# A change to a kernel

A Trainium2 kernel in raw Bass. Each change is traced through the code before it is run; then its result is given, and at the end why.

## The inputs

From the reference program:

~~~python
kernel_name = 'mk_macaron_d2_jaxref_r8_792da3'
~~~

The reference program's inputs, by name, type and shape:

~~~text
L0_attn_x: float32 [1, 2048, 128]
L0_attn_wq: float32 [128, 128]
L0_attn_wk: float32 [128, 128]
L0_attn_wv: float32 [128, 128]
L0_attn_wo: float32 [128, 128]
L0_attn_bo: float32 [128]
L0_ffn_Wr: float32 [8, 128]
L0_ffn_W1: float32 [8, 128, 512]
L0_ffn_b1: float32 [8, 512]
L0_ffn_Wo: float32 [512, 128]
L0_ffn_bo: float32 [128]
L0_ffn_gamma: float32 [128]
L0_ffn_beta: float32 [128]
L1_attn_W: float32 [384, 128]
L1_attn_b: float32 [384]
L1_ffn_W1: float32 [512, 128]
L1_ffn_b1: float32 [512]
L1_ffn_W2: float32 [128, 512]
L1_ffn_b2: float32 [128]
~~~

## The kernel

This version passes the check below. Parts that the changes do not touch are left out, as marked.

~~~python
from contextlib import ExitStack
import concourse.bass as bass
from concourse import mybir
F32 = mybir.dt.float32
BF16 = mybir.dt.bfloat16
F16 = mybir.dt.float16
I32 = mybir.dt.int32
ALU = mybir.AluOpType
ACT = mybir.ActivationFunctionType
AX = mybir.AxisListType
P = 128
T = 2048
D = 128
NB = T // P
CH = 512
NCH = T // CH
BPC = CH // P
H = 16
DH = D // H
G = 4
NG = H // G
# ... lines 22 to 24 left out
HT = HID // P
# ... lines 26 to 35 left out
SLOT = 32
COLS = P // SLOT
MAX_ROW = TERMS
MAX_PARTS = 2
MAX_UNIT = 16384.0
VW = 32
# ... lines 42 to 54 left out
def macaron_layers(nc, x_in, wq, wk, wv, wo, bo, wr, w1, b1, wo2, bo2, gamma, beta,
# ... lines 56 to 59 left out
    def sb(name, shape, dt=F32):
        if name not in buffers:
            buffers[name] = stack.enter_context(nc.sbuf_tensor(name, shape, dt))
        return buffers[name]
    def sem(name):
        names[0] += 1
        return stack.enter_context(nc.semaphore(f"{name}_{names[0]}"))
    with stack:
        blk = stack.enter_context(nc.Block())
        psum = stack.enter_context(nc.psum_tensor("psum", [P, 8, CH], F32))
        x_res = sb("x_res", [P, NB, D])
        ident = sb("ident", [P, P])
        ident_bf = sb("ident_bf", [P, P], BF16)
        later_keys = sb("later_keys", [P, P], BF16)
# ... lines 74 to 79 left out
        q_slots = sb("q_slots", [P, NG, T], F16)
        k_slots = sb("k_slots", [P, H, T], F16)
# ... lines 82 to 170 left out
        class Norms:
# ... lines 172 to 176 left out
            def begin(self, dve, own, scratch, chunk):
                if self.arrived and chunk in self.arrived:
                    lo = chunk * BPC
                    size = 1 if chunk == self.order[1] else BPC
                    for b in range(lo, lo + BPC, size):
                        rows = slice(b, b + size)
# ... lines 183 to 217 left out
        class Projection:
            V_BANK = 3
# ... lines 220 to 267 left out
            def low_parts(self, dve, n):
                for m in range(2):
                    dve.wait_ge(self.hi_ready, 2 * n + m + 1)
                    both, src = self.parts_of(n, m), self.qk_bank(n, m)
                    if self.biased:
                        dve.scalar_tensor_tensor(out=both[:, 1, :], in0=src, scalar=qk_bias[:, m:m + 1],
                                                 in1=both[:, 0, :], op0=ALU.add,
                                                 op1=ALU.subtract).then_inc(self.lo_ready, 1)
                    else:
                        dve.tensor_tensor(both[:, 1, :], src, both[:, 0, :], ALU.subtract).then_inc(self.lo_ready, 1)
            def values_out(self, dve, n):
# ... lines 279 to 281 left out
                src = psum[:, self.V_BANK, :].rearrange("p (b h d) -> p b h d", h=H, d=DH)
# ... lines 283 to 289 left out
        def expert_layer(first, order, given, norms, next_norms, released=None, following=None):
# ... lines 291 to 308 left out
            gelu_done, down_done, y_ready = sem("gelu_done"), sem("down_done"), sem("y_ready")
# ... lines 310 to 350 left out
            if first:
# ... lines 352 to 354 left out
                def _(sp):
# ... lines 356 to 362 left out
                    for dst, src in ((bo2_bc[:, :], row(bo2)),
# ... lines 364 to 371 left out
                        sp.dma_start(dst, src).then_inc(later_loaded, 16)
# ... lines 373 to 377 left out
                    sp.dma_start(slot_dram[0][:, :, TERMS, :],
                                 k_slots[:, 1, :]).then_inc(rest_rows_stored, 16)
                    sp.dma_start(slot_dram[1][:, MAX_PARTS:DH, TERMS, :],
                                 k_slots[0:H * (DH - MAX_PARTS), 1, :]).then_inc(rest_rows_stored, 16)
                    sp.dma_start(slot_dram[1][:, 0:MAX_PARTS, TERMS, :],
                                 k_slots[0:H * MAX_PARTS, 0, :]).then_inc(rest_rows_stored, 16)
                    zeros = k_slots[:, 2:2 + H // 2, :].rearrange("p h t -> p (h t)").bitcast(F32)
                    for half in range(2):
                        rows = slice(half * E * T // 2, (half + 1) * E * T // 2)
                        sp.dma_start(region_dram[rows, :].rearrange("(p r) d -> p (r d)", p=P),
# ... lines 388 to 392 left out
            def _(pe):
# ... lines 394 to 408 left out
                def choices(n):
                    pe.wait_ge(onehot_ready, n + 1)
                    bank = psum[0:NPART * E, PREP_BANK, 0:CH // 2].bitcast(BF16)
                    for i in range(BPC):
                        last = pe.transpose(bank[:, i * P:(i + 1) * P],
                                            onehot[:, n * BPC + i, :, :].rearrange("p r e -> p (r e)"), ident_bf[:, :])
                    last.then_inc(oht_psum, 1)
                def masks_of(k):
# ... lines 417 to 420 left out
                    for i in range(BPC):
                        last = pe.matmul(psum[:, MASK_BANKS + k % 2, i * P:(i + 1) * P],
                                         onehot[:, n * BPC + i, 0, e:e + 1].broadcast_to([P, P]), ident_bf[:, :],
                                         start=True, stop=True)
                    last.then_inc(mask_psum, 1)
                def expert(k):
# ... lines 427 to 430 left out
                    for t in range(HT):
                        if e == 0 and n >= 1:
                            pe.wait_ge(gelu_done, HT * (n - 1) + t + 1)
# ... lines 434 to 438 left out
                def biases(n):
                    pe.wait_ge(oht_ready, n + 1)
                    if first and n == 0:
                        pe.wait_ge(b1_moved, 16 * NPART)
                    for t in range(HT):
# ... lines 444 to 461 stand in the diff
                    pe.wait_ge(router_loaded, 32)
                    for t in range(HT):
                        pe.transpose(psum[:, 1, (t + 1) * E:(t + 2) * E], b1_in[:, t * P:(t + 1) * P], ident[0:E, 0:E])
                    pe.transpose(psum[:, 1, 0:E], wr_in, ident[0:E, 0:E]).then_inc(weights_on_pe, 1)
                    transposes(0)
# ... lines 467 to 539 left out
            def _(act):
# ... lines 541 to 554 left out
                def gelus(n):
                    for t in range(HT):
# ... lines 557 to 559 left out
                        act.activation(hidden[:, n % 2, t, :], psum[:, t, :], ACT.Gelu,
                                       scale=unscale[:, 0:1]).then_inc(gelu_done, 1)
# ... lines 562 to 585 left out
            def _(pool):
                if first:
                    pool.memset(ident[:, :], 0.0).then_inc(masks_zeroed, 1)
                    pool.memset(ident_bf[:, :], 0.0).then_inc(masks_zeroed, 1)
                    pool.memset(later_keys[:, :], 0.0).then_inc(masks_zeroed, 1)
                    pool.memset(ones_mat[:, :], 1.0).then_inc(masks_done, 1)
                    pool.wait_ge(masks_zeroed, 3)
                    pool.affine_select(out=ident[:, :], in_=ident[:, :], compare_op=ALU.not_equal, fill=1.0,
                                       base=0, pattern=[[-1, P]], channel_multiplier=1).then_inc(masks_done, 1)
                    pool.affine_select(out=ident_bf[:, :], in_=ident_bf[:, :], compare_op=ALU.not_equal, fill=1.0,
                                       base=0, pattern=[[-1, P]], channel_multiplier=1).then_inc(masks_done, 1)
                    pool.affine_select(out=later_keys[:, :], in_=later_keys[:, :], compare_op=ALU.is_ge, fill=NEG,
                                       base=0, pattern=[[1, P]], channel_multiplier=-1).then_inc(masks_done, 1)
                    pool.iota(rank[:, :], pattern=[[-1, E]], base=E, channel_multiplier=0,
# ... lines 600 to 605 left out
                    pool.iota(tile_rank[:, :], pattern=[[1, TILES]], base=0, channel_multiplier=0,
                              allow_small_or_imprecise_dtypes=True).then_inc(sorting_set, 1)
                    pool.iota(expert_no[:, :], pattern=[[0, 1]], base=0, channel_multiplier=1,
# ... lines 609 to 613 left out
                    pool.affine_select(out=earlier[:, :], in_=earlier[:, :], compare_op=ALU.is_gt, fill=0.0,
                                       base=0, pattern=[[1, P]], channel_multiplier=-1).then_inc(sorting_set, 1)
                    pool.iota(region_rows[0:1, :], pattern=[[T, E]], base=0, channel_multiplier=0,
# ... lines 617 to 619 left out
                for n in range(NCH):
# ... lines 621 to 626 left out
                    if first and n == 2:
                        for h in range(H):
                            pool.memset(k_slots[:, h, :].bitcast(I32), 0).then_inc(slots_set, 1)
                        pool.wait_ge(slots_set, H)
                        pool.memset(k_slots[0:H * MAX_PARTS, 0, :], MAX_UNIT).then_inc(slots_set, 1)
            @blk.vector
            def _(dve):
# ... lines 634 to 636 left out
                def rest_of_x(n):
                    dve.wait_ge(xhi_ready, n + 1)
                    dve.wait_ge(xnt_ready, n + 1)
                    dve.scalar_tensor_tensor(out=x_parts[:, n % 2, 1, :], in0=xn_t[:, n * CH:(n + 1) * CH], scalar=X_SCALE,
                                             in1=x_parts[:, n % 2, 0, :], op0=ALU.mult,
                                             op1=ALU.subtract).then_inc(xlo_ready, 1)
                def choose(n):
# ... lines 644 to 650 left out
                    own(dve.tensor_tensor(tied[:, :, :], logit[:, :, :], per_block(top[:, :]), ALU.is_ge))
# ... lines 652 to 665 left out
                def finish(n):
# ... lines 667 to 672 left out
                    norm_stats(dve, own, s2, y, lo, BPC)
                    norm_rstd(dve, own, s2, 1e-12, lo, BPC)
                    for b in range(lo, hi):
                        own(norm_apply(dve, s2, xn, y, b))
                    own.wait()
# ... lines 678 to 683 stand in the diff
                    dve.wait_ge(weights_on_pe, 1)
                    dve.tensor_copy(wr_t[:, :], psum[:, 1, 0:E]).then_inc(weights_on_dve, 1)
                    for half in range(2):
                        dve.wait_ge(w1_loaded[half], 16)
                        own(dve.tensor_reduce(wmax[:, half:half + 1], w1_in[:, half * E // 2:(half + 1) * E // 2, :],
# ... lines 689 to 710 left out
                def split_w1(e):
                    dve.wait_ge(w1_high, e + 1)
                    dve.scalar_tensor_tensor(out=w1_parts[:, e, 1, :], in0=w1_in[:, e, :], scalar=w1_scale[:, 0:1],
                                             in1=w1_parts[:, e, 0, :], op0=ALU.mult,
                                             op1=ALU.subtract).then_inc(w1_split, 1)
                def split_b1():
# ... lines 717 to 720 left out
                    own(dve.tensor_tensor(b1_rest, b1_in, b1_split[:, 0, :], ALU.subtract))
# ... lines 722 to 724 left out
                    dve.tensor_tensor(b1_split[:, 2, :], b1_rest, b1_split[:, 1, :],
                                      ALU.subtract).then_inc(b1_split_ready, 1)
                def other_weights_a():
# ... lines 728 to 732 left out
                    for m, src in ((0, fw1_in), (1, fw2_in)):
                        dve.tensor_reduce(abs_sum[:, m:m + 1], src, axis=AX.X, op=ALU.add,
                                          apply_absolute_value=True).then_inc(sums_ready, 1)
                def other_weights_b():
# ... lines 737 to 743 left out
                    for m, src in ((0, fw1_in), (1, fw2_in)):
                        own(dve.tensor_scalar(below[:, m, :], src, half_gamma[:, 1, m:m + 1], None, ALU.is_lt))
                        own.wait()
                        dve.scalar_tensor_tensor(out=tern[:, m, :], in0=src, scalar=half_gamma[:, 0, m:m + 1],
                                                 in1=below[:, m, :], op0=ALU.is_gt,
                                                 op1=ALU.subtract).then_inc(tern_ready, 1)
# ... lines 750 to 757 left out
                def qk_scales(part):
# ... lines 759 to 773 left out
                    else:
# ... lines 775 to 791 left out
                        for layer, w in ((0, w_qkv0), (1, w_qkv1)):
                            own(dve.tensor_scalar(w[:, 0:2, :], w[:, 0:2, :], qk_scale[:, layer:layer + 1], None,
# ... lines 794 to 805 left out
                for k in range(NCH * E):
# ... lines 807 to 821 left out
                        normalise(n + 1)
                    if e == 3 and n + 1 < NCH:
                        rest_of_x(n + 1)
                    if e == 4 and n + 1 < NCH:
                        choose(n + 1)
                    if e == 5 and n >= 1:
# ... lines 828 to 835 stand in the diff
                        other_weights_a()
                    if first and (n, e) == (1, 7):
                        other_weights_b()
                    if first and (n, e) == (2, 7):
                        other_weights_c()
                        qk_scales(0)
# ... lines 842 to 845 left out
        class DenseChunk:
            MASK_BANK, NX = 4, 4
            def __init__(self, chunk, early, place, norms):
# ... lines 849 to 853 left out
                self.cols = slice(2 * CH, 3 * CH)
                self.own_parts = parts[:, 6 * CH:8 * CH].rearrange("p (r t) -> p r t", r=2)
                self.x_mask = parts[:, 8 * CH:16 * CH].rearrange("p (k r t) -> p k r t", k=self.NX, r=2)
                self.mask_sb = q_slots[:, :, :].rearrange("p g t -> p (g t)")[
# ... lines 858 to 867 left out
            def turn_early(self, pe):
                for j, c in enumerate(self.early):
# ... lines 870 to 873 left out
            def copies(self, act, bank):
                act.activation(self.own_parts[:, 0, :], psum[:, bank, :], ACT.Copy, scale=X_SCALE).then_inc(self.hi_ready, 1)
                act.copy(xn_t[:, self.cols], psum[:, bank, :]).then_inc(self.turned_out, 1)
            def low_part(self, dve):
                dve.wait_ge(self.hi_ready, 1)
                dve.wait_ge(self.turned_out, 1)
                return dve.scalar_tensor_tensor(out=self.own_parts[:, 1, :], in0=xn_t[:, self.cols], scalar=X_SCALE,
                                                in1=self.own_parts[:, 0, :], op0=ALU.mult, op1=ALU.subtract)
            def logits(self, pe, bank):
                pe.wait_ge(self.turned_out, 1)
                for i in range(BPC):
                    last = pe.matmul(psum[:, bank, i * E:(i + 1) * E],
                                     xn_t[:, self.cols.start + i * P:self.cols.start + (i + 1) * P], wr_t[:, :],
                                     start=True, stop=True)
                return last
            def choose(self, dve, own, lo, n, copies):
# ... lines 890 to 895 left out
                own(dve.tensor_tensor(tied[:, 0:n, :], logit[:, 0:n, :], per_block(top[:, 0:n]), ALU.is_ge))
# ... lines 897 to 908 left out
            def mask_of(self, pe, e):
# ... lines 910 to 912 left out
                for i in range(BPC):
                    last = pe.matmul(psum[:, self.MASK_BANK, i * P:(i + 1) * P],
                                     self.onehot[:, self.place + i, 0, e:e + 1].broadcast_to([P, P]), ident_bf[:, :],
                                     start=True, stop=True)
                last.then_inc(self.mask_psum, 1)
            def masked(self, dve, e):
# ... lines 919 to 924 left out
        def sorting_expert_layer(dense_chunk, batches, norms, next_norms, features, released):
# ... lines 926 to 932 left out
            place_in = {c: n * BPC for n, c in enumerate(sorted_chunks + [dense])}
            turned_cols = {c: slice(n * CH, (n + 1) * CH) for c, n in zip(sorted_chunks, (3, 0, 1))}
            dense_rows = slice(dense * BPC, (dense + 1) * BPC)
# ... lines 936 to 942 left out
            before = sb("before", [P, E], BF16)
# ... lines 944 to 972 left out
            experts_done, gelu_done, down_done = sem("experts_done"), sem("gelu_done"), sem("down_done")
# ... lines 974 to 976 left out
            arrived[first_back] += [sem(f"rows_arrived{first_back}") for _ in range(BPC - 1)]
# ... lines 978 to 992 left out
            def _(pe):
# ... lines 994 to 998 left out
                def logits(chunks, bank):
                    pe.wait_ge(turned_out, TURN_ORDER.index(chunks[-1]) + 1)
                    for n, c in enumerate(chunks):
                        cols = turned_cols[c].start
# ... lines 1003 to 1067 left out
                def tiles(n):
# ... lines 1069 to 1073 left out
                    for t in range(HT):
                        pe.wait_ge(gelu_done, HT * n + t + 1)
# ... lines 1076 to 1085 left out
                def down(n):
                    pe.wait_ge(gelu_done, HT * (n + 1))
# ... lines 1088 to 1140 left out
            def _(act):
# ... lines 1142 to 1155 left out
                def gelu(n, t):
# ... lines 1157 to 1159 left out
                    act.activation(hidden[:, n % 2, t, :], psum[:, t, :], ACT.Gelu, scale=unscale[:, 0:1]).then_inc(gelu_done, 1)
# ... lines 1161 to 1184 left out
            def _(pool):
# ... lines 1186 to 1197 left out
                def add_beta(c):
                    rows = slice(c * BPC, (c + 1) * BPC)
# ... lines 1200 to 1236 left out
            def _(dve):
# ... lines 1238 to 1300 left out
                def low_part(n):
                    dve.wait_ge(hi_ready, n + 1)
                    dve.scalar_tensor_tensor(out=x_parts[:, n % XBUFS, 1, :], in0=psum[:, T_BANKS + n % 2, :], scalar=X_SCALE,
                                             in1=x_parts[:, n % XBUFS, 0, :], op0=ALU.mult,
                                             op1=ALU.subtract).then_inc(lo_ready, 1)
# ... lines 1306 to 1366 left out
            def _(sp):
# ... lines 1368 to 1426 left out
        def ternary_layer(features, given, norms, next_norms, released, following=None):
# ... lines 1428 to 1435 left out
            def _(pe):
# ... lines 1437 to 1476 left out
            def _(act):
# ... lines 1478 to 1495 left out
            def _(pool):
# ... lines 1497 to 1503 left out
            def _(dve):
# ... lines 1505 to 1547 left out
            def _(sp):
# ... lines 1549 to 1555 left out
        HALF = NG // 2
        STEPS = [(g, c) for c in range(NCH) for g in range(HALF)] + \
                [(g, c) for c in reversed(range(NCH)) for g in range(HALF, NG)]
        AHEAD = 2
# ... lines 1560 to 1565 left out
        def max_units_of(step):
            units = []
            for i in range(BPC):
                for kc in range(step[1] + 1):
                    heads = CH // unit_width(step, i, kc)
                    units += [(step, i, kc, h, heads) for h in range(0, G, heads)]
            return units
        def columns_of_quad(q):
            (_, c), j = q
            return CH - max(0, j - BPC * c) * P
        def columns_of_unit(u):
            step, i, kc, _, heads = u
            return heads * (unit_width(step, i, kc) + (P if kc == step[1] else 0))
        def units_beside_quads():
            deadlines, quad_cost, unit_cost = [], [0], [0]
            for n, s in enumerate(STEPS):
                if n >= AHEAD:
# ... lines 1583 to 1598 left out
        TURNS = [t for s in STEPS[:AHEAD] for t in ((None, max_units_of(s)), (None, []))]
        units_left = [u for s in STEPS[AHEAD:] for u in max_units_of(s)]
        for q, count in zip([q for s in STEPS for q in quads_of(s)], units_beside_quads()):
            TURNS.append((q, units_left[:count]))
            units_left = units_left[count:]
        assert not units_left
        TURNS += [(None, [])] * 5
        parts_stored = [sem(f"parts_stored{i}") for i in range(2)]
# ... lines 1607 to 1612 stand in the diff
            NP = 4
            probs = hidden[:, :, :, :].rearrange("p a (b c) q -> p (a b) c q", c=2)
            out_t = xn_t[:, 0:2 * CH].rearrange("p (a q) -> p a q", a=2)
            ctx_t = parts[:, :].bitcast(F32)
            recip = sb("recip", [P, 2, BPC, G])
# ... lines 1618 to 1626 stand in the diff
            def load_k_rows(engine, n, h):
                cols = slice(n * CH, (n + 1) * CH)
                return engine.dma_start(k_slots[rows_of(h), h::G, cols],
                                        slot_dram[1].rearrange("(g h) d i t -> h (d i) g t", h=G)[h, :, :, cols])
            ring_read, ring_full, o_bank_set = sem("ring_read"), sem("ring_full"), sem("o_bank_set")
            negmax_ready = sem("negmax_ready")
            scores_done, exp_done, pv_done = sem("scores_done"), sem("exp_done"), sem("pv_done")
            out_copied = sem("out_copied")
            S_BANKS, O_BANK, RING_BANKS, RING = 0, 4, 5, 3
            LATE_NORM, LAST_PROJECTION = 1, 3
# ... lines 1637 to 1642 stand in the diff
            def late_work():
                plan, ended_m, ended_q = [], [], []
                for q, units in TURNS:
                    m_now = [u[0] for u in units if u == max_units_of(u[0])[-1]]
                    q_now = [q[0]] if q and q[1] == BPC * (q[0][1] + 1) - 1 else []
# ... lines 1648 to 1654 left out
            for turn, (_, _, _, turn_out) in enumerate(PLAN):
# ... lines 1656 to 1664 left out
            LAST_QUAD = max(turn for turn, (q, _) in enumerate(TURNS) if q)
# ... lines 1666 to 1669 left out
            RING_ITEMS, ring_no = [], {}
            for (_, units), (_, turn_max, _, turn_out) in zip(TURNS, PLAN):
                RING_ITEMS.append([("scores", u) for u in units] + [("max", s) for s in turn_max] +
                                  [("out", s) for s in turn_out])
                RING_ITEMS[-1] += tail.get(len(RING_ITEMS) - 1, [])
                RING_ITEMS[-1] += {LAST_QUAD - 5: ahead_items[:1], LAST_QUAD - 3: ahead_items[1:]}.get(len(RING_ITEMS) - 1, [])
                for item in RING_ITEMS[-1]:
                    ring_no[item] = len(ring_no)
            final = list(ring_no)[-1]
            if features:
                features.last_split = ring_read, ring_no["feature", 1] + 1
            last_unit = {s: max(n for item, n in ring_no.items() if item[0] == "scores" and item[1][0] == s)
                         for s in STEPS}
            def rows32(m):
                return slice(SLOT * m, SLOT * (m + 1))
            def diagonal_part(rows, heads):
                return rows.rearrange("p (a k) -> p a k", a=heads)[:, :, -P:]
# ... lines 1687 to 1689 left out
            def _(pe):
                def score_tile(q, pr):
                    (g, c), j = q
                    n = quad_no[q]
                    off = first_query(q)
                    if j == 0 and pr == 0:
                        pe.wait_ge(negmax_landed[step_no[q[0]] % 4],
                                   negmax_before + 16 * MAX_PARTS * (step_no[q[0]] // 4 + 1))
# ... lines 1698 to 1730 stand in the diff
                    for h in range(G):
                        last = pe.matmul(psum[VW * h:VW * h + DH + 1, O_BANK, cols],
                                         v_aug[:, j, G * g + h, :],
                                         probs[:, (2 * n + h // 2) % NP, h % 2, cols],
                                         start=(j == 0 and side == 0), stop=(j == BPC * (c + 1) - 1))
                    if side == 1 or not halved:
                        last.then_inc(pv_done, 1)
                def ring_item(item):
                    kind, what = item
                    n = ring_no[item]
                    bank = RING_BANKS + n % RING
                    if n >= RING:
                        pe.wait_ge(ring_read, n - RING + 1)
                    if kind == "scores":
                        (g, c), i, kc, h0, heads = what
                        if (g, i, kc, h0) == (0, 0, 0, 0):
                            pe.wait_ge(q_landed[c], 16 * q_loads[c] * (layer + 1))
                            pe.wait_ge(k_landed[c], 16 * k_loads[c] * (layer + 1))
                        w = unit_width(*what[:3])
                        qb = BPC * c + i
                        for a in range(heads):
                            for m in range(COLS):
                                last = pe.matmul(psum[rows32(m), bank, a * w:(a + 1) * w],
                                                 q_slots[:, g, qb * P + m * SLOT:qb * P + (m + 1) * SLOT],
                                                 k_slots[:, G * g + h0 + a, kc * CH:kc * CH + w],
                                                 start=(a == 0), stop=(kc < c))
                        if kc == c:
                            for m in range(COLS):
                                last = pe.matmul(diagonal_part(psum[rows32(m), bank, 0:heads * w], heads),
                                                 later_keys[:, rows32(m)], repeated(ident_bf, heads),
                                                 start=False, stop=True)
                    elif kind == "max":
                        k = step_no[what]
                        pe.wait_ge(negmax_ready, k + 1)
                        last = pe.transpose(psum[0:G * BPC, bank, 0:P], neg_max[:, k % 2, :], ident[:, :])
                    elif kind == "dense turn":
                        last = dense.turn(pe, bank)
                    elif kind == "dense logits":
                        last = dense.logits(pe, bank)
                    elif kind == "feature":
                        last = features.turn_into(pe, what, bank)
                    elif kind == "turned":
                        pe.wait_ge(ring_read, ring_no["out", (NG - 1, what)] + 1)
                        for i in range(BPC):
                            last = pe.transpose(psum[:, bank, i * P:(i + 1) * P], ctx[:, what * BPC + i, :], ident[:, :])
                    elif kind == "project":
                        pe.wait_ge(ring_read, ring_no["turned", what] + 1)
                        for i in range(BPC):
                            b = what * BPC + i
                            last = pe.matmul(psum[:, bank, i * D:(i + 1) * D], ctx_t[:, b * P:(b + 1) * P],
                                             wo_sb[:, :], start=True, stop=True)
                    else:
                        k = step_no[what]
# ... lines 1784 to 1788 left out
                for n in range(NCH - 1):
                    if n >= proj.ahead:
                        proj.queries_keys(pe, n)
                    if proj.ahead <= n + 1 < NCH - 1:
                        proj.transposes(pe, n + 1)
                    proj.values(pe, n)
                pe.wait_ge(*released)
                previous = None
                for turn, ((q, _), items) in enumerate(zip(TURNS, RING_ITEMS)):
                    if turn == LAST_PROJECTION:
                        proj.transposes(pe, NCH - 1)
                        proj.queries_keys(pe, NCH - 1)
                        proj.values(pe, NCH - 1)
                    if turn == LAST_PROJECTION + 1:
                        pe.wait_ge(proj.lo_ready, 2 * NCH)
                        pe.wait_ge(proj.v_ready, NCH)
# ... lines 1805 to 1817 stand in the diff
                            dense.turn_early(pe)
                        ring_item(item)
                    if previous:
                        values(previous, 0, halved)
                    for item in parts_of_turn[1]:
                        ring_item(item)
# ... lines 1824 to 1827 left out
                    if features and turn == LAST_QUAD + 1:
                        pe.wait_ge(ring_read, ring_no["feature", 0] + 1)
# ... lines 1830 to 1832 left out
            def _(act):
                scale = act.alloc_register(f"exp_scale{layer}")
                act.wait_ge(qk_scaled, 1)
                act.reg_load(scale, exp_scale[0:1, layer:layer + 1].bitcast(I32))
                for n in range(proj.ahead, NCH):
                    proj.high_parts(act, n)
                for (q, _), (_, _, copy_out, _), items in zip(TURNS, PLAN, RING_ITEMS):
                    if q:
                        n = quad_no[q]
                        off = first_query(q)
                        for pr in range(2):
                            tile = 2 * n + pr
                            act.wait_ge(scores_done, tile + 1)
                            if tile >= NP:
                                act.wait_ge(pv_done, (tile - NP) // 2 + 1)
                            bank = S_BANKS + 2 * (tile % 2)
                            act.activation(probs[:, tile % NP, :, off:CH], psum[:, bank:bank + 2, off:CH],
                                           ACT.Exp, scale=scale).then_inc(exp_done, 1)
                    for s in copy_out:
                        k = step_no[s]
                        last_quad = quad_no[(s, BPC * (s[1] + 1) - 1)]
                        act.wait_ge(pv_done, last_quad + 1)
                        if k >= 2:
                            act.wait_ge(ring_full, ring_no["out", STEPS[k - 2]] + 1)
                        act.copy(out_t[:, k % 2, :], psum[:, O_BANK, :]).then_inc(out_copied, 1)
                    for kind, what in items:
                        n = ring_no[kind, what]
                        if kind == "dense turn":
                            act.wait_ge(ring_full, n + 1)
                            dense.copies(act, RING_BANKS + n % RING)
                        elif kind == "feature":
                            act.wait_ge(ring_full, n + 1)
                            features.high_part_of(act, what, RING_BANKS + n % RING)
            @blk.vector
            def _(dve):
                own = dve_chain.on(dve)
                dve.wait_ge(proj.lo_ready, 2)
                dve.memset(psum[:, O_BANK, :], 0.0).then_inc(o_bank_set, 1)
                for n in range(NCH - 1):
                    if n >= proj.ahead:
                        proj.low_parts(dve, n)
                    proj.values_out(dve, n)
                for turn, (items, (m_now, _, _, _)) in enumerate(zip(RING_ITEMS, PLAN)):
                    if turn == LATE_NORM:
                        for chunk in proj.norms.order[given:]:
                            proj.norms.make(dve, own, s1, chunk)
                    if turn == LAST_PROJECTION:
                        proj.low_parts(dve, NCH - 1)
                        proj.values_out(dve, NCH - 1)
                        dve.wait_ge(proj.xnt_psum, NCH)
                    for item in items:
                        kind, what = item
                        n = ring_no[item]
                        bank = RING_BANKS + n % RING
                        if kind == "project":
                            rows = x_res[:, what * BPC:(what + 1) * BPC, :]
                            own(dve.tensor_tensor(rows, rows, bcast_blocks(bo_bc, BPC), ALU.add))
                            if item == final:
                                dense.masked(dve, 0)
                        dve.wait_ge(ring_full, n + 1)
                        if kind == "dense turn":
                            dense.low_part(dve).then_inc(ring_read, 1)
                            dve.wait_ge(ring_read, n + 1)
                        elif kind == "dense logits":
                            dve.tensor_copy(dense.logit[:, 0:BPC, :],
                                            psum[:, bank, 0:BPC * E].rearrange("p (b e) -> p b e", e=E)).then_inc(ring_read, 1)
                            dve.wait_ge(ring_read, n + 1)
                            dense.choose(dve, own, dense.place, BPC, NPART)
                        elif kind == "feature":
                            features.low_part_of(dve, what, bank).then_inc(ring_read, 1)
                        elif kind == "scores":
                            s, i, kc, h0, heads = what
                            w = unit_width(s, i, kc)
                            dve.tensor_reduce(part_max[:, step_no[s] % 2, h0:h0 + heads, i, kc],
                                              psum[:, bank, 0:heads * w].rearrange("p (a k) -> p a k", a=heads),
                                              axis=AX.X, op=ALU.max).then_inc(ring_read, 1)
                        elif kind == "turned":
                            dve.tensor_copy(ctx_t[:, what * CH:(what + 1) * CH], psum[:, bank, :]).then_inc(ring_read, 1)
                        elif kind == "project":
                            own.wait()
                            dve.tensor_tensor(rows, psum[:, bank, :].rearrange("p (b d) -> p b d", d=D), rows,
                                              ALU.add).then_inc(ring_read, 1)
                            dve.wait_ge(ring_read, n + 1)
                        elif kind == "max":
                            k = step_no[what]
# ... lines 1918 to 1923 stand in the diff
                                                     in1=nm_parts[:, k % 2, 0, :], op0=ALU.mult,
                                                     op1=ALU.subtract).then_inc(ring_read, 1)
                            dve.wait_ge(ring_read, n + 1)
                        else:
                            (g, c), k = what, step_no[what]
                            rows = psum[:, bank, :].rearrange("p (b h w) -> p b h w", h=G, w=VW)
                            own(dve.reciprocal(recip[:, k % 2, :, :], rows[:, :, :, DH]))
                            own.wait()
                            r = recip[:, k % 2, :, :].rearrange("p b (h a) -> p b h a", a=1)
                            dst = ctx[:, c * BPC:(c + 1) * BPC, g * G * DH:(g + 1) * G * DH]
                            dve.tensor_tensor(dst.rearrange("p b (h d) -> p b h d", d=DH), rows[:, :, :, 0:DH],
                                              r.broadcast_to([P, BPC, G, DH]), ALU.mult).then_inc(ring_read, 1)
                            dve.wait_ge(ring_read, n + 1)
                            if g == NG - 1 and not projected:
                                rows = slice(c * BPC, (c + 1) * BPC)
                                own(dve.tensor_tensor(x_res[:, rows, :], ctx[:, rows, :], x_res[:, rows, :], ALU.add))
                    for s in m_now:
                        k = step_no[s]
                        dve.wait_ge(ring_read, last_unit[s] + 1)
                        if k >= 2:
                            dve.wait_ge(ring_full, ring_no["max", STEPS[k - 2]] + 1)
                        dve.tensor_reduce(neg_max[:, k % 2, :],
                                          part_max[:, k % 2, :, :, 0:s[1] + 1].rearrange("p h i c -> p (h i) c"),
                                          axis=AX.X, op=ALU.max, negate=True).then_inc(negmax_ready, 1)
                    for c, piece in norm_turn.get(turn, []):
# ... lines 1949 to 1958 stand in the diff
                    c = proj.order[n]
                    cols = slice(c * CH, (c + 1) * CH)
                    if n >= 2:
                        sp.wait_ge(parts_stored[n % 2], stored_before + 16 * STORES * (n // 2))
                    for m in range(2):
                        sp.wait_ge(proj.hi_ready, 2 * n + m + 1)
                        high = proj.parts_of(n, m)[:, 0, :].rearrange("p (a t) -> p a t", a=1).broadcast_to([P, 2, CH])
                        sp.dma_start(slot_dram[m][:, :, HIGH_ROWS[m], cols].rearrange("h d i t -> (h d) i t"),
                                     high).then_inc(parts_stored[n % 2], 16)
                    for m in range(2):
                        sp.wait_ge(proj.lo_ready, 2 * n + m + 1)
                        sp.dma_start(slot_dram[m][:, :, LOW_ROW[m], cols],
                                     proj.parts_of(n, m)[:, 1, :]).then_inc(parts_stored[n % 2], 16)
                    sp.wait_ge(parts_stored[n % 2], stored_before + 16 * STORES * (n // 2 + 1))
                    sp.dma_start(q_slots[:, :, cols],
                                 slot_dram[0].rearrange("(g h) d i t -> (h d i) g t", h=G)[:, :, cols]
                                 ).then_inc(q_landed[c], 16)
                    if c == 0:
                        for h in range(G // 2):
                            load_k_rows(sp, c, h).then_inc(q_landed[c], 16)
                for n in range(NCH - 1):
                    slots_of(n)
# ... lines 1981 to 1988 stand in the diff
                    sp.wait_ge(negmax_landed[i], negmax_before + 16 * MAX_PARTS * len(STEPS[i::4]))
            return ring_read, len(ring_no)
        UP, DOWN = (0, 1, 2, 3), (3, 2, 1, 0)
        LATER = (3, 0, 1, 2)
        norms = [Norms(f"xn_ready{i}", order) for i, order in enumerate((UP, UP, DOWN, LATER, LATER, DOWN))]
        projections = {1: Projection(w_qkv0, False, norms[1], UP, 4), 4: Projection(w_qkv1, True, norms[4], LATER, 0)}
# ... lines 1995 to 2006 left out
def kernel(**inputs):
# ... lines 2008 to 2013 left out
    for name in _INS:
        a = _np.ascontiguousarray(inputs[name])
        arrays[f"in_{name}_dram"] = a
        args.append(nc.dram_tensor(f"in_{name}_dram", a.shape, _mybir.dt.from_np(a.dtype), kind="ExternalInput").ap())
    out = nc.dram_tensor("out_0_dram", _OUT_SHAPE, _mybir.dt.float32, kind="ExternalOutput").ap()
# ... lines 2019 to 2021 left out
~~~

## The check

Each version is built for the chip and then run in the instruction-level simulator with its race detector on. The run must end, and the outputs must be finite and agree with the reference within bounds. A version can fail by a data race, a semaphore race, a deadlock, NaN or inf, wrong values, a read of memory that it has not written, or a refusal by the build. The simulator fills memory that was never written with NaN and refuses most reads of bytes that still belong to an earlier tile. The race detector takes semaphore waits and drains, with what follows from them, as order. Queue order serves between TensorE's matmuls and transposes, except in the row-tile case below; on another engine it does not order a compute instruction's write after an earlier compute instruction's read, whatever the distance. It also counts as data races, when nothing orders them, two engines on one PSUM bank and 32-partition quadrant, reads included; two matmuls from different row tiles of one tiling mode into one bank and quadrant; and two Pool instructions in which different Q7 cores both read or both write the same 16 partitions, the cores being counted from each operand's start partition. A wait on an engine's compute instruction covers its earlier compute instructions. Most reads of SBUF or PSUM bytes last written under another tensor's name are refused, padding included.

## Change 1, to the kernel above

~~~diff
--- before.py
+++ after.py
@@ -444,18 +444,18 @@
                         pe.matmul(psum[:, t, :], b1_parts[0:NPART * E, t * P:(t + 1) * P], onehot_t[:, n % 2, :],
                                   start=False, stop=True).then_inc(experts_done, 1)
                 def down(n):
-                    pe.wait_ge(gelu_done, HT * (n + 1))
                     if n >= 1:
                         pe.wait_ge(y_ready, n)
                     if first and n == 0:
                         pe.wait_ge(later_loaded, 16 * N_LATER)
                     if first and n == 2:
                         pe.wait_ge(tern_copied, 1)
-                    for i in range(BPC):
-                        for t in range(HT):
+                    for t in range(HT):
+                        pe.wait_ge(gelu_done, HT * n + t + 1)
+                        for i in range(BPC):
                             last = pe.matmul(psum[:, DOWN_BANK, i * D:(i + 1) * D],
                                              hidden[:, n % 2, t, i * P:(i + 1) * P], wo2_sb[:, t, :],
-                                             start=(t == 0), stop=(t == HT - 1))
+                                             start=(t == 0 and i == 0), stop=(t == HT - 1 and i == BPC - 1))
                     last.then_inc(down_done, 1)
                 def weights_max():
                     pe.wait_ge(masks_done, 5)
@@ -678,6 +678,7 @@
                     own(dve.tensor_tensor(y[:, lo:hi, :], xn[:, lo:hi, :], bcast_blocks(gamma_half, BPC), ALU.mult))
                     own.wait()
                     own(dve.tensor_tensor(x_res[:, lo:hi, :], y[:, lo:hi, :], x_res[:, lo:hi, :], ALU.add))
+                NEXT_NORM_AT = {(2, 7): 0, (3, 1): 1, (3, 7): 2}
                 def next_norm(n):
                     next_norms.make(dve, own, s1, order[n])
                 def scale_of_w1():
@@ -828,8 +829,8 @@
                         finish(n - 1)
                     if following and (n, e) == (3, 7):
                         following.low_parts(dve, 0)
-                    if e == 7 and n >= 1:
-                        next_norm(n - 1)
+                    if (n, e) in NEXT_NORM_AT:
+                        next_norm(NEXT_NORM_AT[n, e])
                     if first and (n, e) == (0, 3):
                         split_b1()
                     if first and (n, e) == (0, 7):
@@ -1607,6 +1608,8 @@
         q_landed = [sem(f"q_landed{n}") for n in range(NCH)]
         k_landed = [sem(f"k_landed{n}") for n in range(NCH)]
         negmax_landed = [sem(f"negmax_landed{i}") for i in range(4)]
+        nm_split = sem("nm_split")
+        probs_masked = sem("probs_masked")
         def attention_layer(proj, layer, projected, given, next_norms, next_given, released, dense=None, features=None):
             s1 = NormScratch("norm")
             ctx = xn
@@ -1618,9 +1621,11 @@
             part_max = sb("part_max", [P, 2, G, BPC, NCH])
             neg_max = sb("neg_max", [P, 2, G * BPC])
             nm_parts = sb("nm_parts", [G * BPC, 2, MAX_PARTS, P], F16)
+            nm_full = sb("nm_full", [G * BPC, 2, P])
             q_loads = [1 + G // 2] + [1] * (NCH - 1)
             k_loads = [G // 2] + [G] * (NCH - 1)
             stored_before = 16 * STORES * (NCH // 2) * layer
+            split_before = MAX_PARTS * (len(STEPS) - AHEAD) * layer
             negmax_before = 16 * MAX_PARTS * (len(STEPS) // 4) * layer
             def rows_of(h):
                 return slice(SLOT * h, SLOT * (h + 1))
@@ -1637,6 +1642,8 @@
             step_no = {s: i for i, s in enumerate(STEPS)}
             quad_no = {q: i for i, q in enumerate(q for q, _ in TURNS if q)}
             diagonal = {q for q in quad_no if q[1] >= BPC * q[0][1]}
+            diagonal_no = {q: i for i, q in enumerate(q for q in quad_no if q in diagonal)}
+            masked_before = 2 * len(diagonal) * layer
             def first_query(q):
                 (_, c), j = q
                 return max(0, j - BPC * c) * P
@@ -1698,33 +1705,19 @@
                     tile = 2 * n + pr
                     if tile >= 2:
                         pe.wait_ge(exp_done, tile - 1)
-                    masked = q in diagonal and pr == 0
-                    columns = [slice(off, off + P), slice(off + P, CH)] if masked and off + P < CH else [slice(off, CH)]
-                    for cols in columns:
-                        for par in range(2):
-                            rows = rows_of(2 * pr + par)
-                            last = pe.matmul(psum[:, S_BANKS + 2 * (tile % 2) + par, cols],
-                                             k_slots[rows, G * g + 2 * pr + par, j * P:(j + 1) * P],
-                                             q_slots[rows, g, c * CH + cols.start:c * CH + cols.stop],
-                                             start=not masked, stop=(q not in diagonal or masked) and cols.stop == CH)
-                    if q not in diagonal or masked:
-                        last.then_inc(scores_done, 1)
-                def mask_tile(q, pr):
-                    off = first_query(q)
-                    tile = 2 * quad_no[q] + pr
-                    if pr == 0 and tile >= 2:
-                        pe.wait_ge(exp_done, tile - 1)
                     for par in range(2):
-                        for m in range(COLS):
-                            last = pe.matmul(psum[rows32(m), S_BANKS + 2 * (tile % 2) + par, off:off + P],
-                                             ident_bf[:, rows32(m)], later_keys[:, :], start=(pr == 0), stop=(pr == 1))
-                    if pr == 1:
-                        last.then_inc(scores_done, 1)
+                        rows = rows_of(2 * pr + par)
+                        last = pe.matmul(psum[:, S_BANKS + 2 * (tile % 2) + par, off:CH],
+                                         k_slots[rows, G * g + 2 * pr + par, j * P:(j + 1) * P],
+                                         q_slots[rows, g, c * CH + off:(c + 1) * CH], start=True, stop=True)
+                    last.then_inc(scores_done, 1)
                 def values(q, side, halved):
                     (g, c), j = q
                     n = quad_no[q]
                     off = first_query(q)
                     pe.wait_ge(exp_done, 2 * n + 2)
+                    if q in diagonal:
+                        pe.wait_ge(probs_masked, masked_before + 2 * (diagonal_no[q] + 1))
                     if j == 0:
                         pe.wait_ge(*((out_copied, step_no[q[0]]) if step_no[q[0]] else (o_bank_set, 1)))
                     cols = {0: slice(off, max(off, CH // 2)), 1: slice(max(off, CH // 2), CH)}[side] if halved else slice(off, CH)
@@ -1805,13 +1798,9 @@
                     halved = bool(previous) and len(items) >= 3 and first_query(previous) < CH // 2
                     parts_of_turn = [items[:1], items[1:2], items[2:]] if halved else [items[:(len(items) + 1) // 2], [],
                                                                                        items[(len(items) + 1) // 2:]]
-                    if q in diagonal:
-                        mask_tile(q, 0)
                     if q:
                         score_tile(q, 0)
                         score_tile(q, 1)
-                    if q in diagonal:
-                        mask_tile(q, 1)
                     for item in parts_of_turn[0]:
                         if dense and item == final:
                             dense.mask_of(pe, 0)
@@ -1918,6 +1907,11 @@
                             if k >= 2:
                                 dve.wait_ge(negmax_landed[(k - 2) % 4], negmax_before + 16 * MAX_PARTS * ((k - 2) // 4 + 1))
                             src = psum[0:G * BPC, bank, 0:P]
+                            if k >= AHEAD:
+                                dve.tensor_scalar(nm_full[:, k % 2, :], src, 1.0 / MAX_UNIT, None,
+                                                  ALU.mult).then_inc(ring_read, 1)
+                                dve.wait_ge(ring_read, n + 1)
+                                continue
                             own(dve.tensor_scalar(nm_parts[:, k % 2, 0, :], src, 1.0 / MAX_UNIT, None, ALU.mult))
                             own.wait()
                             dve.scalar_tensor_tensor(out=nm_parts[:, k % 2, 1, :], in0=src, scalar=1.0 / MAX_UNIT,
@@ -1949,10 +1943,34 @@
                         next_norms.make_piece(dve, own, s1, c, piece)
             @blk.gpsimd
             def _(pool):
-                for n, c in enumerate(proj.order):
+                def load_chunk(n):
+                    c = proj.order[n]
                     pool.wait_ge(parts_stored[n % 2], stored_before + 16 * STORES * (n // 2 + 1))
                     for h in range(G // 2 if c == 0 else 0, G):
                         load_k_rows(pool, c, h).then_inc(k_landed[c], 16)
+                def drop_later_keys(q):
+                    off = first_query(q)
+                    for tile in (2 * quad_no[q], 2 * quad_no[q] + 1):
+                        pool.wait_ge(exp_done, tile + 1)
+                        block = probs[:, tile % NP, :, off:off + P]
+                        pool.affine_select(out=block, in_=block, compare_op=ALU.is_ge, fill=0.0, base=0,
+                                           pattern=[[0, 2], [1, P]], channel_multiplier=-1).then_inc(probs_masked, 1)
+                def split_max(k):
+                    pool.wait_ge(ring_read, ring_no["max", STEPS[k]] + 1)
+                    pool.tensor_copy(nm_parts[:, k % 2, 0, :], nm_full[:, k % 2, :]).then_inc(nm_split, 1)
+                    pool.wait_ge(nm_split, split_before + MAX_PARTS * (k - AHEAD) + 1)
+                    pool.tensor_tensor(nm_parts[:, k % 2, 1, :], nm_full[:, k % 2, :], nm_parts[:, k % 2, 0, :],
+                                       ALU.subtract).then_inc(nm_split, 1)
+                for n in range(NCH - 1):
+                    load_chunk(n)
+                for (q, _), items in zip(TURNS, RING_ITEMS):
+                    if q == (STEPS[1], 0):
+                        load_chunk(NCH - 1)
+                    if q in diagonal:
+                        drop_later_keys(q)
+                    for kind, what in items:
+                        if kind == "max" and step_no[what] >= AHEAD:
+                            split_max(step_no[what])
             @blk.sync
             def _(sp):
                 def slots_of(n):
@@ -1981,8 +1999,11 @@
                 for k, (g, c) in enumerate(STEPS):
                     if k == AHEAD:
                         slots_of(NCH - 1)
-                    sp.wait_ge(ring_read, ring_no["max", STEPS[k]] + 1)
+                    if k < AHEAD:
+                        sp.wait_ge(ring_read, ring_no["max", STEPS[k]] + 1)
                     for r in range(MAX_PARTS):
+                        if k >= AHEAD:
+                            sp.wait_ge(nm_split, split_before + MAX_PARTS * (k - AHEAD) + r + 1)
                         sp.dma_start(q_slots[MAX_ROW + r * (TERMS + 1)::SLOT, g, c * CH:(c + 1) * CH],
                                      nm_parts[:, k % 2, r, :]).then_inc(negmax_landed[k % 4], 16)
                 for i in range(4):
~~~

### Trace

1. Hunks in order.
- `down(n)`: t outer, i inner; `gelu_done` wait per t; one `start`, one `stop` for the whole `DOWN_BANK`.
- `NEXT_NORM_AT`: `next_norm(0)` moves from (1,7) to (2,7), `next_norm(1)` from (2,7) to (3,1); `next_norm(2)` stays at (3,7).
- New semaphores `nm_split`, `probs_masked`; new fp32 buffer `nm_full` [16, 2, 128]; offsets `split_before`, `masked_before`; `diagonal_no`.
- `score_tile`: unmasked, `start=True, stop=True`; `mask_tile` and its calls removed; `values` waits on `probs_masked`.
- DVE "max" item: for k >= 2 it writes only `nm_full`, increments `ring_read`, continues.
- Pool: `load_chunk`, `drop_later_keys` (in place on `probs`), `split_max` (writes `nm_parts`).
- SP: for k >= 2 waits on `nm_split` instead of `ring_read`.

2. `down(n)`. Does one `start` serve four column groups? BPC = 4, D = 128: 512 fp32 columns, one bank, all 128 partitions. The Trainium skill, "PSUM — Partial Sum Buffer", states that a first matmul clears the written-bits of the whole bank on the quadrants it writes, and that later groups on disjoint columns find their bits clear and overwrite. So t = 0, i = 1..3 overwrite and t >= 1 add. Each t reads `hidden[:, n % 2, t, ...]` behind `gelu_done >= HT * n + t + 1`, the increment of exactly that Gelu. `y_ready >= n` still stands ahead of the first write. `last` is the final matmul, and TensorE finishes matmuls in order.

3. `NEXT_NORM_AT`. `finish(n - 1)` runs at e == 5: `finish(0)` at (1,5), `finish(1)` at (2,5), `finish(2)` at (3,5). Each norm still follows its finish: 0 at (2,7), 1 at (3,1), 2 at (3,7), in the same order. `following.low_parts(dve, 0)` at (3,7) needs chunk 0's norm, made at (2,7). The TensorE consumers of these norms are left out, so a cycle through them cannot be traced.

4. Removed `mask_tile`. Its wait `exp_done >= tile - 1` for pr = 0 is repeated in `score_tile` for every tile >= 2. `scores_done` now rises once per tile: tile + 1 after tile, which is what ACT waits for. The two `par` matmuls use row tiles `rows_of(2 * pr + par)` and write banks `2 * (tile % 2) + par`, different banks. Bank pair 0/1 always gets row tiles 0/1, pair 2/3 tiles 2/3.

5. `drop_later_keys` as synchronisation. Quad 0 (c = 0, j = 0, off = 0): tiles 0, 1; ACT writes `probs[:, 0]`, `exp_done` = 1; Pool waits `tile + 1` = 1, rewrites columns 0:128, `probs_masked` = 1, then 2 after tile 1. `values` waits `2 * (0 + 1)` = 2. ACT rewrites slot 0 at tile 4 behind `pv_done >= 1`, which follows `values`, which follows the Pool write. Diagonal quads: 4 per step, 16 steps, 64; `masked_before` = 128 for layer 1, the total of layer 0. The pattern `[[0, 2], [1, P]]` with multiplier -1 keeps query >= key and matches the [128, 2, 128] block; SBUF operands are legal on Pool. The two selects touch different slots, each core on its own 16 partitions.

6. `split_max`. `nm_full[:, k % 2]` is written by DVE under its own name, and Pool reads it behind `ring_read >= ring_no["max", ...] + 1`. For k = 2, layer 0: copy gives `nm_split` 1, the wait is 0 + 0 + 1, the subtract gives 2; SP waits 1 and 2. For k = 15: 27 and 28; `split_before` = 2 × 14 = 28. Does Pool overwrite `nm_parts[:, k % 2]` while the DMA of k - 2 reads it? The kept line `dve.wait_ge(negmax_landed[(k - 2) % 4], ...)` precedes the DVE write that Pool waits on, so the order carries over. The same wait orders DVE's rewrite of `nm_full` after Pool's reads at k - 2, since the r = 1 DMA waited on `nm_split`. All operands start at partition 0 with 16 partitions: core 0 only.

7. Cycles on Pool. Within a turn Pool waits for `exp_done` of q, which needs scores issued earlier in the same TensorE turn, then for "max" items of that turn. `values(previous)` needs the drop of the previous turn, behind the previous turn's splits, whose ring items are all issued earlier. `load_chunk(3)` sits at q == (STEPS[1], 0): TURNS has four max turns (0-3), STEPS[0] = (0,0) has quads at turns 4-7, so turn 8. It needs `slots_of(3)`, which SP runs after the DMAs of k = 0, 1 and after the projection at turn 3. Chunk 3's k rows are first awaited in units of step (0,3), k = 6. If the plan issued those units before turn 8, TensorE would wait on `k_landed[3]` while Pool needs `exp_done` up to turn 7; the unit scheduling lines are left out, but units are taken in step order and steps 2 to 5 come first.

8. Values before the mask. Previously `later_keys` (fill `NEG`) was added in PSUM, so every argument of Exp was score minus row maximum, at most about 0. The maximum is still causal: the "scores" item adds `later_keys` to the diagonal part before `tensor_reduce`. Now `act.activation(probs[...off:CH], ..., ACT.Exp, scale=scale)` also evaluates later keys, whose score may exceed that maximum. Query 0 has a maximum over one key only, so the excess is the difference of two scores. Can it overflow? fp32 or bf16 overflows near exp(88), fp16 near exp(11). `probs` views `hidden`, whose dtype line is left out. Printed lines show care for large scores: q and k are kept as F16 high and low parts, the maximum is carried in two parts with `MAX_UNIT = 16384.0`, and a whole exact-maximum pass exists. No 1/sqrt(DH) is visible beside `exp_scale`, and the input scale is not given. A kernel that spends that much on the exact maximum suggests a wide spread of scores, so an excess beyond the limit among 16 heads × 16 blocks × about 8000 later pairs per layer is plausible.

9. Does an inf survive? The select replaces those elements with 0.0 before `values` reads them, so outputs can stay finite. The inf would still be written by ACT and read by Pool, which counts as inf on the way.

10. Weighing. The semaphore counts of steps 4 to 6 agree with their waits for first and last trips and for both layers; no race or cycle follows from the printed lines. The tightest new access is Pool's write of `nm_parts`, closed by the `negmax_landed[(k - 2) % 4]` wait on DVE. The one open point is the unmasked Exp of step 8, which depends on data and dtype, not on schedule. The forecast is an inf from Exp in a diagonal block, with a pass the close alternative if the score spread is narrow.

Verdict before the run: it produces NaN or inf (chance of passing: 45 in 100).

### Result

The version produced NaN or inf.

~~~text
NonfiniteError: dt.float32@psum_set:[[4096, 128], [1, 1024]]_acted has 150 nonfinite elements, 0.11444091796875%
~~~

## Trying a fix

Step 8 found this fault. The [128, 1024] float32 operand on `psum_set` is one two-bank Exp input; 150 of its 131072 activated elements are nonfinite. Later-key scores must be bounded before Exp. A DVE cap at 0.0 does so, counted on the existing `o_bank_set`, leaving Pool's select in place.

~~~diff
--- before.py
+++ after.py
@@ -1833,4 +1833,6 @@
                             tile = 2 * n + pr
                             act.wait_ge(scores_done, tile + 1)
+                            if q in diagonal:
+                                act.wait_ge(o_bank_set, 2 * diagonal_no[q] + pr + 2)
                             if tile >= NP:
                                 act.wait_ge(pv_done, (tile - NP) // 2 + 1)
@@ -1870,4 +1872,13 @@
                         proj.values_out(dve, NCH - 1)
                         dve.wait_ge(proj.xnt_psum, NCH)
+                    q = TURNS[turn][0]
+                    if q in diagonal:
+                        off = first_query(q)
+                        for pr in range(2):
+                            tile = 2 * quad_no[q] + pr
+                            dve.wait_ge(scores_done, tile + 1)
+                            bank = S_BANKS + 2 * (tile % 2)
+                            block = psum[:, bank:bank + 2, off:off + P]
+                            dve.tensor_scalar(block, block, 0.0, None, ALU.min).then_inc(o_bank_set, 1)
                     for item in items:
                         kind, what = item
~~~

Allowed scores already have their causal maximum subtracted, so a cap at 0.0 changes them only by rounding while bounding every later key. `o_bank_set` is made per layer and raised only by DVE: 1 by the memset, then once per diagonal tile, so TensorE's wait for 1 still holds and no semaphore is added. Scores are issued before a turn's ring items, so no cycle appears. The remaining risks are a hidden second fault and the rounding cap; a pass is likelier. Chance of passing: 80 in 100.

The patched version passed the check.

The pass confirms that capping later-key scores before Exp cures the overflow; it was not run on a chip. Pool's select and the removal of the mask matmuls stay. ACT's Exp on a diagonal tile now waits for DVE as well as TensorE, so that direct handover is given up. The cap assumes a positive `exp_scale`, whose lines are left out. The change's other hunks passed only together, so none is proven alone.

## Why change 1 failed

The rule comes from the message: an activation result must be finite when it is computed, here from a float32 PSUM operand, whatever overwrites it later.

`drop_later_keys` waits on `exp_done`, so it can only follow the inf. Before the change `mask_tile` protected the same Exp line: it added `later_keys` in PSUM before `scores_done` rose.

On a chip the select with `fill=0.0` would likely replace those elements before `values` reads them, so likely only the checker objects (not run).

The trace in hindsight. Step 8 decided it, with step 9. Step 8 rested on a guess about the score spread and on the left-out dtype of `hidden`; the message names the float32 PSUM operand, so the limit passed was most likely that of float32, near exp(88).

Step 7 misplaces one thing: in Pool's loop `drop_later_keys(q)` stands ahead of the same turn's `split_max` calls, so the previous turn's drop is behind the splits of the turns before it, not behind its own turn's. Its finding of no cycle does not depend on this. Step 7's "k = 6" covers `UP` only: with `LATER`, `load_chunk(3)` likely loads chunk 2, first needed at k = 4; the assignment of `proj.order` is left out.

Steps 3 and 7 rested on left-out lines. The patched version keeps `down`, `NEXT_NORM_AT`, `split_max`, `drop_later_keys` and the late `load_chunk`, and it ran to the end with outputs within bounds. That bears out the findings of steps 2 to 7 in the simulator, with the DVE cap added.

To carry over. When a mask moves from before an activation to after it, check whether the arguments that it used to cover can overflow, as later keys' scores above a causal maximum do in Exp here, since the simulator refuses a nonfinite activation result even if it is overwritten afterwards.
